# A change to a kernel

A Trainium2 kernel in raw Bass. Each change is traced through the code before it is run; then its result is given, and at the end why.

## The kernel

This version passes the check below. Parts that the changes do not touch are left out, as marked.

~~~python
# ... lines 1 to 3 stand in the diff
ALU = mybir.AluOpType
ACT = mybir.ActivationFunctionType
AX = mybir.AxisListType
F32 = mybir.dt.float32
F32R = mybir.dt.float32r
BF16 = mybir.dt.bfloat16
ds = bass.ds
P = 128
B, L, D = 2, 2048, 256
TOK = B * L
KD = D // P
TPB = 4
BT = TPB * P
NBLK = TOK // BT
NBB = NBLK // B
# ... lines 19 to 25 left out
HEADS, HD = 16, 16
GH = 4
NG = HEADS // GH
NGB = B * NG
KV = 4
# ... lines 31 to 40 left out
NE, FFN = 8, 512
# ... lines 42 to 45 left out
        self.eng, self.sem, self.start, self.n = eng, sem, 0, 0
# ... lines 47 to 57 left out
def front(nc, A, M):
    with ExitStack() as ctx:
        def sb(name, shape, dt=F32):
            return ctx.enter_context(nc.sbuf_tensor(name, shape, dt))
        def sem(name):
            return nc.alloc_semaphore(name)
        NXN = 3
        OWN = 3
        x_in = sb("f_x", [P, NBLK, TPB, D])
        xn = [sb(f"f_xn{s}", [P, TPB, D]) for s in range(NXN)]
# ... lines 68 to 71 left out
        rs = sb("f_rs", [P, NBLK, TPB])
# ... lines 73 to 78 left out
        aug_r = sb("f_augr", [P, NAUG], F32R)
# ... lines 80 to 82 left out
        part = [sb(f"f_part{i}", [P, BT]) for i in range(2)]
        tr = [[M["ps"][2 * i + k] for k in range(KD)] for i in range(2)]
        bu = [M["ps"][4 + i] for i in range(2)]
        ident, xnT, f2, pw, r1, r2 = M["ident"], M["xnT"], M["f2"], M["pw"], M["r1"], M["r2"]
        s_const, s_params = sem("front_consts_loaded"), sem("front_params_loaded")
        s_x = M["s_moved"]
        s_var, s_sd, s_rs = sem("front_var_ready"), sem("front_sd_ready"), sem("front_inverse_ready")
        s_xn, s_xd, s_tr = sem("front_xn_ready"), sem("front_xn_first_ready"), sem("front_transposed")
        s_xnT, s_bu, s_f = sem("front_xnT_ready"), sem("front_bu_ready"), sem("front_bu_scaled")
        s_dve, s_exp, s_arg, s_tanh, s_cf = (sem("front_dve"), sem("front_exp"), sem("front_tanh_arg"),
                                             sem("front_tanh"), sem("front_coefs"))
        s_step, s_pool, s_pw = sem("front_matrix_ready"), sem("front_pool"), sem("front_powers_ready")
        s_aug, s_augr, s_augst = sem("front_aug_loaded"), sem("front_aug_rounded"), sem("front_aug_stored")
        x_d = A["x"].rearrange("b (n p) d -> p (b n) d", p=P)
        block = ctx.enter_context(nc.Block())
        def vector_load(eng, dst, src, done):
            with nc.allow_non_contiguous_dma(reason="a vector, one feature per partition"):
                eng.dma_start(dst, src).then_inc(done, 16)
        @block.sync
        def _(sp):
# ... lines 103 to 109 left out
            for dst, src in ((M["wa"][:, :, :], A["w_qkv"].rearrange("(k p) m -> p k m", p=P)),
# ... lines 111 to 113 left out
                sp.dma_start(dst, src).then_inc(M["s_mid_weights"], 16)
            sp.dma_start(aug[:, :], A["c_aug"]).then_inc(s_aug, 16)
            sp.wait_ge(s_augr, 1)
            sp.dma_start(M["aug_d"].rearrange("r h t -> (r h t)").rearrange("(p n) -> p n", p=P),
                         aug_r[:, :].bitcast(F32)).then_inc(s_augst, 16)
            sp.wait_ge(s_augst, 16)
        @block.gpsimd
        def _(pool):
            g = nc.gpsimd
            ch = Chain(pool, s_pool)
            pool.dma_start(ident[:, :], A["c_ident"]).then_inc(s_const, 16)
# ... lines 125 to 166 left out
        C = {n: cf[:, i:i + 1] for i, n in enumerate(
            ("e", "e1", "step", "G", "A", "sg", "S", "iS", "s2", "al", "z", "th", "c1", "c2"))}
        @block.scalar
        def _(act):
# ... lines 171 to 186 left out
            def take(n):
                b, at = n // NBB, n % NBB * BT
                for k in range(KD):
                    act.wait_ge(s_tr, n * KD + k + 1)
                    nc.scalar.activation(xnT[:, b, k, at:at + BT], tr[n % 2][k][:, :], ACT.Copy).then_inc(s_xnT, 1)
                act.wait_ge(s_bu, n + 1)
                nc.scalar.activation(f2[:, n * BT:(n + 1) * BT], bu[n % 2][:, :], ACT.Copy,
                                     scale=C["c2"]).then_inc(s_f, 1)
            act.wait_ge(s_arg, 1)
            nc.scalar.activation(C["th"], C["z"], ACT.Tanh, scale=1.0 / 1.99).then_inc(s_tanh, 1)
            deviation(0)
            deviation(1)
            act.wait_ge(s_cf, 1)
# ... lines 200 to 231 left out
        def _(dve):
# ... lines 233 to 258 left out
            ch.did(v.tensor_scalar(C["A"], par[:, 2:3], 0.0, None, ALU.max))
# ... lines 260 to 273 left out
            ch.did(v.tensor_copy(pw[:, 0, 2:3], C["iS"]))
            ch.settle()
            dve.sem_inc(s_cf, 1)
            inverse(0)
            statistics(1)
            dve.wait_ge(s_tanh, 1)
            ch.did(v.tensor_scalar(pw[:, 0, 3:4], C["th"], -1.99, 1.0, ALU.mult, ALU.add))
            ch.did(v.tensor_scalar(pw[:, 0, 1:2], C["th"], -1.99, None, ALU.mult))
            ch.settle()
            dve.sem_inc(s_step, 1)
# ... lines 284 to 339 left out
    for name, shape in (("c_mat", [P, D]), ("w_raw", [P, KD, D]), ("wa", [P, KD, 3 * D]), ("ba", [P, 4]),
                        ("bv", [P, D]), ("wb", [P, KD, 2 * D + 3 * KV * HD]), ("cos", [P, L]), ("sin", [P, L]),
                        ("cols", [P, KD, 4])):
        M[name] = ctx.enter_context(nc.sbuf_tensor("m_" + name, shape, F32))
# ... lines 344 to 347 left out
    at = HALF * j + n * HD
# ... lines 349 to 353 left out
        at = HALF * j + n * HD
# ... lines 355 to 357 left out
    at = HALF * j + DOTS
# ... lines 359 to 361 left out
    at, heads = HALF * j + DOTS, slice(j * PAIRS, (j + 1) * PAIRS)
# ... lines 363 to 365 left out
        def sb(name, shape, dt=F32):
            return ctx.enter_context(nc.sbuf_tensor(name, shape, dt))
        def sem(name):
            return nc.alloc_semaphore(name)
        ps, ident, xnT, y = M["ps"], M["ident"], M["xnT"], M["f2"]
        x_in = [sb(f"m_x{s}", [P, TPB, D]) for s in range(2)]
        x1 = [sb(f"m_x1{s}", [P, TPB, D]) for s in range(2)]
# ... lines 373 to 385 left out
        rs = sb("m_rs", [P, 2, TPB])
# ... lines 387 to 395 left out
        part = [sb(f"m_part{m}", [P, 2, BT], F32R) for m in range(NS)]
        s_w = M["s_mid_weights"]
        s_y, s_term = sem("mid_y_ready"), sem("mid_carried")
        s_x = [sem(f"mid_x_loaded{s}") for s in range(2)]
# ... lines 400 to 406 left out
        s_hi, s_xf, s_lo = sem("mid_high_part"), sem("mid_rope_ready"), sem("mid_low_part")
        s_va = sem("mid_v_ready")
        s_st = [sem(f"mid_rows_stored{s}") for s in range(2)]
        s_pst, s_vst = M["s_moved"][:NS], M["s_moved"][NS]
        s_ms, s_rsd = sem("mid_mean_square"), sem("mid_rms_ready")
        s_dve, s_act, s_zero = sem("mid_dve"), sem("mid_act"), sem("mid_zeroed")
        x_d = A["x"].rearrange("b (n p) d -> p (b n) d", p=P)
        x1_d = M["x1_d"].rearrange("(n p) d -> p n d", p=P)
        xn_d = M["xn_d"].rearrange("(n p) d -> p n d", p=P)
# ... lines 416 to 619 left out
                def high(m):
                    n = P if m < 6 else KV * HD
                    if m < 4:
                        act.wait_ge(s_pr, blk * 13 + (m + 1))
                    else:
                        act.wait_ge(s_xf, blk * 3 + (m - 3))
                    act.wait_ge(s_pst[m], blk * 16 + 16)
                    if m < 4:
                        sc.activation(part[m][:, 0, :], ps[BANK[m]][:, :], ACT.Identity,
                                      bias=ba[:, m:m + 1]).then_inc(s_hi, 1)
                    else:
                        sc.activation(part[m][0:n, 0, :], xf[(blk % 2 * NS + m) % 2][0:n, :], ACT.Copy).then_inc(s_hi, 1)
# ... lines 632 to 765 left out
STEPS = 2 * NGB
QB = 512
NQB = L // QB
# ... lines 769 to 771 left out
NPB = 16
# ... lines 773 to 805 left out
    last = [(what, k) for what, k in work if k < whole[what]]
    return first, work, last
def slot_table(work):
    at, held = {}, []
# ... lines 810 to 817 left out
def attention(nc, A, M):
    FILL = 2
    with ExitStack() as ctx:
        def sb(name, shape, dt=F32):
            return ctx.enter_context(nc.sbuf_tensor(name, shape, dt))
        def sem(name):
            return nc.alloc_semaphore(name)
        ps, ident = M["ps"], M["ident"]
# ... lines 826 to 837 left out
        zeros = sb("a_zeros", [P, FILL, DR])
        numbers = sb("a_numbers", [P, TOK // P])
# ... lines 840 to 844 left out
        s_mt = sem("att_max_pair_scored")
        s_md = sem("att_max_tile_reduced")
        s_top = sem("att_row_maxima")
        s_hi = sem("att_max_high_part")
        s_mp = sem("att_max_parts_ready")
        s_rt = sem("att_max_rows_turned")
        s_re = sem("att_max_rows_copied")
        s_mr = [sem(f"att_max_rows_stored{i}") for i in range(NQB)]
        s_sc = sem("att_pair_scored")
# ... lines 854 to 858 left out
        s_os = [sem(f"att_rows_stored{i}") for i in range(2)]
        s_dve = sem("att_dve")
        BEFORE, WORK, LAST = orders()
        HELD = slot_table(WORK)[1]
        HELD += [("pad", 0)] * (-len(HELD) % RING)
        NSC = 2 * NSP
        EX0, PV0, OE0, TT0, TE0, RT0, RE0, MP0, TOP0, MD0 = 16, NPB // GH, 1, 2, NQB, 1, NQB, 1, NQB, 512
        NL = 2 * (2 * NPROD + 2) * 16
        NMR = 2 * 16
        FILLS = 8
# ... lines 869 to 922 left out
        def _(sp):
# ... lines 924 to 946 left out
            def step(t):
                tb = t - NGB if t >= NGB else t
                b, g = tb // NG, tb % NG
                ao = M["ao_d"][t // NGB].rearrange("(k p) c -> p k c", p=P)
                for what, n in work_of(t):
                    if what == "rows":
                        rows(t, n)
                    elif what == "turn":
                        sp.wait_ge(s_te, t * NQB + (n + 1 + TE0))
# ... lines 956 to 961 stand in the diff
        @block.gpsimd
        def _(pool):
            s_z = sem("att_zeroed")
            pool.sem_inc(s_mp, MP0)
            nc.gpsimd.memset(zeros[:, :, :], 0.0).then_inc(s_z, 1)
            pool.dma_start(numbers[:, :], A["c_ids"]).then_inc(s_zs, 16)
            pool.wait_ge(s_z, 1)
            pool.wait_ge(s_zs, 16)
            nc.gpsimd.tensor_copy(zeros[:, :, D], numbers[:, 0:1].to_broadcast([P, FILL])).then_inc(s_z, 1)
            pool.wait_ge(s_z, 2)
            hs = M["hs_d"].rearrange("(n p) d -> p n d", p=P)
            def empty_rows(i):
                pool.dma_start(hs[:, i * FILL:(i + 1) * FILL, :], zeros[:, :, :]).then_inc(s_zs, 16)
            def parts(t, n):
                high, low = (mpart[:, :, c, :].rearrange("p j (h k) -> p j h k", h=PAIRS) for c in range(2))
                top = row_top[:, :, :].rearrange("p (j h) k -> p j h k", j=2)
                pool.wait_ge(s_top, t * NQB + (n + 1 + TOP0))
                pool.wait_ge(s_rt, t * NQB + (n + RT0))
                nothing = zeros[:, 0, 0:4 * GH].rearrange("p (j h k) -> p j h k", j=2, h=PAIRS)
                nc.gpsimd.tensor_tensor(high, top, nothing, ALU.add).then_inc(s_hi, 1)
                pool.wait_ge(s_hi, t * NQB + (n + 1))
                nc.gpsimd.tensor_tensor(low, top, high.bitcast(F32), ALU.subtract).then_inc(s_mp, 1)
            for n in range(AHEAD):
                parts(0, n)
            for i in range(STEPS * FILLS, HSROWS // P // FILL):
                empty_rows(i)
            def step(t):
                for what, n in work_of(t):
                    if what == "rows":
                        parts(t, n)
                    elif what == "score" and (n - SLEAD) % LOAD_EVERY == 1 and (
                            n - SLEAD) // LOAD_EVERY < len(LOADS) and t + 2 < STEPS:
                        pool.wait_ge(s_pv, t * NGR + PV0)
                        pool.wait_ge(s_sc, t * NSP + n)
                        load(pool, t + 2, LOADS[(n - SLEAD) // LOAD_EVERY])
                    elif what == "score" and (n - SLEAD) % FILL_EVERY == 4:
                        empty_rows(t * FILLS + (n - SLEAD) // FILL_EVERY)
# ... lines 999 to 1158 left out
            def step(t):
                work = work_of(t)
                slot_of = slot_table(work)[0]
                for what, n in work:
                    if what == "score":
                        exponentials(t, n, slot_of[what, n])
                    elif what == "rows":
                        rows(t, n, slot_of[what, n] % RING)
                    elif what == "value":
                        qb, kt, _ = SCORES[n * PAIRS]
                        if kt == 4 * qb + 3:
                            act.wait_ge(s_tt, t * NQB + (qb - 2 + 1 + TT0))
                            act.wait_ge(s_pv, t * NGR + (n + 1 + PV0))
                            nc.scalar.activation(o_sb[qb % 2][:, :], ps_o[:, :], ACT.Copy).then_inc(s_oe, 1)
# ... lines 1173 to 1175 left out
        def _(dve):
# ... lines 1177 to 1200 left out
            def step(t):
                work = work_of(t)
                slot_of = slot_table(work)[0]
                for what, n in work:
                    if what == "max":
                        max_pair(t, n, [(slot_of[what, n] + j) % RING for j in range(2)])
                    elif what == "turn":
                        turned = ps[slot_of[what, n] % RING].rearrange("p (j h c) -> p j h c", j=4, h=GH)
                        dve.wait_ge(s_te, t * NQB + (n + TE0))
                        dve.wait_ge(s_tt, t * NQB + (n + 1 + TT0))
                        ch.did(v.reciprocal(rec[:, :, :], turned[:, :, :, HD]))
                        ch.settle()
                        dve.wait_ge(s_os[n % 2], t * (NQB // 2 * 16) + (n // 2 * 16 + 16))
                        v.tensor_tensor(o_row[n % 2][:, :, :].rearrange("p j (h c) -> p j h c", h=GH),
                                        turned[:, :, :, 0:HD],
                                        rec[:, :, :].unsqueeze(3).to_broadcast([P, 4, GH, HD]), ALU.mult
# ... lines 1217 to 1222 stand in the diff
DR = D + 2
HSROWS = NE * TOK + NE * TR
def after(nc, A, M, out):
    with ExitStack() as ctx:
        def sb(name, shape, dt=F32):
            return ctx.enter_context(nc.sbuf_tensor(name, shape, dt))
# ... lines 1229 to 1249 stand in the diff
        first = sb("p_first", [P, TPB])
# ... lines 1251 to 1255 left out
        odds = sb("p_odds", [P, NBLK, TPB])
        den = sb("p_den", [P, TPB])
# ... lines 1258 to 1263 left out
        ids = sb("p_ids", [P, TOK // P])
# ... lines 1265 to 1267 left out
        need, end, count = (sb(f"p_{n}", [P, NE]) for n in ("need", "end", "count"))
# ... lines 1269 to 1277 stand in the diff
        s_h, s_ht, s_hT = sem("post_h_ready"), sem("post_h_turned"), sem("post_hT_ready")
        s_lt, s_lc, s_lx, s_lg = (sem("post_logits_transposed"), sem("post_logits_copied"),
                                  sem("post_logits_turned"), sem("post_logits_ready"))
        s_hk = sem("post_h_kept")
        s_st = [sem(f"post_residual_stored{s}") for s in range(2)]
        s_gap, s_odds = sem("post_logit_gap"), sem("post_odds")
        s_sel, s_pre, s_take = sem("post_experts_chosen"), sem("post_places_counted"), sem("post_places_read")
        s_place, s_sc, s_cnt = sem("post_places_ready"), sem("post_rows_scattered"), sem("post_totals_ready")
        s_dve = sem("post_dve")
        rows = [M["ao_d"][0], M["ao_d"][1], M["x1_d"], M["xn_d"]]
        rows = [d.rearrange("(n p) d -> p n d", p=P) for d in rows]
        out_v = out.rearrange("(n p) d -> p n d", p=P)
        w13_d = A["w13"].rearrange("e (k p) m -> p e k m", p=P)
# ... lines 1291 to 1293 left out
        def _(sp):
            def load(n):
                s = n % 2
                for tile, d in zip((ao[0][s], ao[1][s], x1[s], xn[s]), rows):
                    sp.dma_start(tile[:, :, :], d[:, n * TPB:(n + 1) * TPB, :]).then_inc(s_in[s], 16)
            def store(n):
                sp.dma_start(out_v[:, n * TPB:(n + 1) * TPB, :], res[n % 2][:, :, :]).then_inc(s_st[n % 2], 16)
            def expert(e):
                if e >= 2:
                    sp.wait_ge(M["s_high"], e - 1)
# ... lines 1304 to 1316 stand in the diff
                             (sums[:, 0, :], "c_sums")):
                sp.dma_start(dst, A[src]).then_inc(s_k, 16)
# ... lines 1319 to 1325 left out
            for n in range(NBLK - 2, NBLK):
                sp.wait_ge(s_xp, n + 1)
                store(n)
            for s in range(2):
                sp.wait_ge(s_st[s], NBLK // 2 * 16)
        @block.gpsimd
        def _(pool):
            g = nc.gpsimd
            g.memset(ones[:, :], 1.0).then_inc(s_one, 1)
            g.memset(lgT[:, :], 0.0).then_inc(s_one, 1)
            def scatter(n):
                pool.wait_ge(s_place, n + 1)
                for c in range(2):
# ... lines 1339 to 1362 stand in the diff
                s = n % 2
# ... lines 1364 to 1369 stand in the diff
                            ins = pe.transpose(ps[2 * a + k][:, j * P:(j + 1) * P],
                                               ao[a][s][:, j, k * P:(k + 1) * P], ident[:, :])
# ... lines 1372 to 1382 left out
            def back(n):
# ... lines 1384 to 1390 stand in the diff
                    ins = pe.matmul(ps[2][0:NE, :], gate[:, k, :], h2T[:, k, :],
# ... lines 1392 to 1405 stand in the diff
                pe.matmul(to.rearrange("p (j e) -> p j e", e=NE), ones[:, :],
                          sums[:, n, :].unsqueeze(1).to_broadcast([P, TPB, NE]), start=False, stop=False)
# ... lines 1408 to 1414 left out
            for n in range(NBLK):
                if n + 1 < NBLK:
                    front(n + 1)
# ... lines 1418 to 1426 stand in the diff
        def _(act):
# ... lines 1428 to 1440 left out
            def back(n):
                for k in range(KD):
                    act.wait_ge(s_ht, n * KD + (k + 1))
                    sc.activation(h2T[:, k, :], ps[k][:, :], ACT.Copy).then_inc(s_hT, 1)
                act.wait_ge(s_lt, n + 1)
                sc.activation(lgT[0:NE, :], ps[2][0:NE, :], ACT.Copy).then_inc(s_lc, 1)
# ... lines 1447 to 1449 left out
            def high(e):
                own = M["w13"][:, e * KD:(e + 1) * KD, :]
                act.wait_ge(M["s_w13"][e % 2], e // 2 * 16 + 16)
                sc.activation(own, own.bitcast(F32), ACT.Copy).then_inc(M["s_high"], 1)
            act.wait_ge(s_one, 1)
            turned(0)
            norm(0)
# ... lines 1457 to 1471 stand in the diff
        def _(dve):
# ... lines 1473 to 1475 left out
            def step(ins):
                ch.did(ins)
                ch.settle()
            def residual(n):
                s = n % 2
# ... lines 1481 to 1486 stand in the diff
                    ch.did(v.tensor_tensor(res[s][:, two, :], ps[4 + q].rearrange("p (j d) -> p j d", j=2),
                                           x1[s][:, two, :], ALU.add))
# ... lines 1489 to 1497 left out
                v.tensor_tensor(res[s][:, :, :], res[s][:, :, :], xp[:, :, :], ALU.add).then_inc(s_xp, 1)
            def norm(n):
                dve.wait_ge(s_sq, n + 1)
# ... lines 1501 to 1510 stand in the diff
                dve.wait_ge(s_lx, n + 1)
                v.tensor_copy(lg[:, :, :], ps[3].rearrange("p (j e) -> p j e", j=TPB)[:, :, 0:NE]).then_inc(s_lg, 1)
                dve.wait_ge(s_lg, n + 1)
# ... lines 1514 to 1530 left out
            def places(n):
# ... lines 1532 to 1536 left out
                dve.wait_ge(s_take, n + 1)
                step(v.tensor_reduce(posf[:, :, :], picked[:, :, :, :], AX.X, ALU.add))
                step(v.tensor_copy(pos[:, n, :, :], posf[:, :, :]))
# ... lines 1540 to 1547 stand in the diff
                step(v.tensor_tensor(count[:, :], ps[0][:, 0:NE], start[:, :], ALU.subtract))
                step(v.tensor_tensor(more[:, :, :], count[:, :].unsqueeze(2).to_broadcast([P, NE, PER]),
# ... lines 1550 to 1564 left out
            norm(0)
# ... lines 1566 to 1574 stand in the diff
            logits(NBLK - 1)
# ... lines 1576 to 1581 stand in the diff
            return ctx.enter_context(nc.sbuf_tensor(name, shape, dt))
        def sem(name):
            return nc.alloc_semaphore(name)
        ps, ident, w13, w2, pos = M["ps"], M["ident"], M["w13"], M["w2"], M["pos"]
# ... lines 1586 to 1592 stand in the diff
        y = [sb(f"e_y{r}", [P, D]) for r in range(R)]
        token = [sb(f"e_token{r}", [P, 1], mybir.dt.uint32) for r in range(R)]
        weight = [sb(f"e_weight{r}", [P, 1]) for r in range(R)]
        last = [sb(f"e_last{c}", [P, DR]) for c in range(2)]
        sum0 = sb("e_sum0", [P, D])
        ps_g, ps_u = ps[0:2], ps[2:4]
        ps_t, ps_h, ps_y = ps[4:7]
# ... lines 1600 to 1608 stand in the diff
        s_st = [sem(f"exp_results_stored{r}") for r in range(R)]
        s_add, s_ok = sem("exp_results_added"), sem("exp_addition_landed")
# ... lines 1611 to 1617 stand in the diff
        def _(sp):
            for r in range(R):
                sp.sem_inc(s_st[r], 16)
# ... lines 1621 to 1623 left out
            def load(n, s):
                sp.wait_ge(s_ht, n + 1)
                sp.wait_ge(s_tag, n + 1)
                sp.dma_start(x_in[s][:, :], hs_d[:, ds(rows_of(n), 1), :].rearrange("p o d -> p (o d)")
                             ).then_inc(s_x[s], 16)
# ... lines 1629 to 1641 left out
            sp.wait_ge(s_add, NTILES * 16)
            sp.dma_start(out[0:P, :], sum0[:, :]).then_inc(s_first, 16)
            sp.wait_ge(s_first, STORED)
# ... lines 1645 to 1656 stand in the diff
                    pool.sem_inc(s_ok, 1)
# ... lines 1658 to 1669 stand in the diff
            pe.sem_inc(s_gt, AHEAD)
            pe.sem_inc(s_dn, AHEAD)
            pe.wait_ge(M["s_high"], NE)
# ... lines 1673 to 1682 left out
            def up(n, s):
                e = expert(n)
                pe.wait_ge(s_hT, n + (1 + AHEAD))
# ... lines 1686 to 1695 stand in the diff
# ... lines 1696 to 1733 left out
# ... lines 1734 to 1742 stand in the diff
                nc.scalar.activation(hT[0][s][:, :, :].rearrange("p k t -> p (k t)"), ps_h[:, 0:D],
                                     ACT.Copy).then_inc(s_hi, 1)
# ... lines 1745 to 1767 left out
        def _(dve):
# ... lines 1769 to 1787 left out
            def result(i, n, r):
                dve.wait_ge(s_dn, n + (1 + AHEAD))
# ... lines 1790 to 1799 stand in the diff
# ... lines 1800 to 1822 left out
def program(nc, A, out):
    with ExitStack() as ctx:
        def dram(name, shape, dt=F32):
            return nc.dram_tensor(name, shape, dt).ap()
        M = {"x1_d": dram("x1_rows", (TOK, D)), "xn_d": dram("xn_rows", (TOK, D)),
             "qa_d": dram("qa_parts", (2, B * D, L), F32), "ka_d": dram("ka_parts", (2, B * D, L), F32),
             "qb_d": dram("qb_parts", (2, B * D, L), F32), "kb_d": dram("kb_parts", (2, B * KV * HD, L), F32),
             "aug_d": dram("aug_rows", (2 * SLOPED + 2, HEADS, L), F32),
             "va_d": dram("va_tiles", (TOK, HEADS * VW)), "vb_d": dram("vb_tiles", (TOK, KV * VW)),
             "hs_d": dram("expert_rows", (HSROWS, DR)),
# ... lines 1833 to 1835 left out
        M["ident"] = ctx.enter_context(nc.sbuf_tensor("ident", [P, P], F32))
        with ExitStack() as early:
            def of_both(name, shape, dt):
                return early.enter_context(nc.sbuf_tensor(name, shape, dt))
# ... lines 1840 to 1845 left out
            with ExitStack() as first:
                def sb(name, shape, dt=F32):
                    return first.enter_context(nc.sbuf_tensor(name, shape, dt))
# ... lines 1849 to 1854 left out
                M["s_moved"] = [nc.alloc_semaphore(f"x_loaded_or_parts_stored{n}") for n in range(NBLK)]
# ... lines 1856 to 1861 stand in the diff
# ... lines 1862 to 1865 left out
        M["w13"] = keep("w13", [P, NE * KD, 2 * FFN], F32R)
# ... lines 1867 to 1872 stand in the diff
    import numpy as np
# ... lines 1874 to 1896 left out
    pos = np.arange(L, dtype=np.float32)[None, :]
# ... lines 1898 to 1901 left out
    at = np.arange(HEADS).reshape(NG, PAIRS, 2).transpose(0, 2, 1).reshape(-1)
# ... lines 1903 to 1927 left out
    feed, A = {}, {}
# ... lines 1929 to 1931 left out
        A[name] = nc.dram_tensor(f"in_{name}", a.shape, _mybir.dt.from_np(a.dtype), kind="ExternalInput").ap()
# ... lines 1933 to 1936 left out
~~~

## The check

Each version is built for the chip and then run in the instruction-level simulator with its race detector on. The run must end, and the outputs must be finite and agree with the reference within bounds. A version can fail by a data race, a semaphore race, a deadlock, NaN or inf, wrong values, a read of memory that it has not written, or a refusal by the build. The simulator fills memory that was never written with NaN and refuses most reads of bytes that still belong to an earlier tile. The race detector takes semaphore waits and drains, with what follows from them, as order. Queue order serves between TensorE's matmuls and transposes, except in the row-tile case below; on another engine it does not order a compute instruction's write after an earlier compute instruction's read, whatever the distance. It also counts as data races, when nothing orders them, two engines on one PSUM bank and 32-partition quadrant, reads included; two matmuls from different row tiles of one tiling mode into one bank and quadrant; and two Pool instructions in which different Q7 cores both read or both write the same 16 partitions, the cores being counted from each operand's start partition. A wait on an engine's compute instruction covers its earlier compute instructions. Most reads of SBUF or PSUM bytes last written under another tensor's name are refused, padding included.

## Change 1, to the kernel above

~~~diff
--- before.py
+++ after.py
@@ -1,3 +1,4 @@
+import math
 from contextlib import ExitStack
 import concourse.bass as bass
 from concourse import mybir
@@ -956,6 +957,10 @@
                         sp.dma_start(ao[:, ds(b * KT + n * 4, 4), ds(g * (GH * HD), GH * HD)],
                                      o_row[n % 2][:, :, :]).then_inc(s_os[n % 2], 16)
             for t in range(STEPS):
+                if t == STEPS - 1:
+                    for o in range(2):
+                        sp.wait_ge(s_os[o], (STEPS - 2) * NQB // 2 * 16 + 16)
+                    first_rows(sp, A, M)
                 step(t)
             for o in range(2):
                 sp.wait_ge(s_os[o], STEPS * NQB // 2 * 16 + 16)
@@ -1217,6 +1222,36 @@
                                         ).then_inc(s_te, 1)
             for t in range(STEPS):
                 step(t)
+SBUF_END = 229344
+F32_BYTES = 4
+def at_top(nc, M):
+    at = SBUF_END
+    def place(name, shape, dt=F32):
+        nonlocal at
+        at -= math.prod(shape[1:]) * F32_BYTES
+        return nc.alloc_sbuf_tensor_at(name, shape, dt, offset=at)
+    M["rows0"] = [place(f"t_rows{i}", [P, TPB, D]) for i in range(4)]
+    M["w_post"] = [place(f"t_w{i}", [P, KD, D]) for i in range(2)]
+    M["bo"], M["ln2"], M["gate"] = place("t_bo", [P, D]), place("t_ln2", [P, D]), place("t_gate", [P, KD, NE])
+    M["top"] = at
+    at = SBUF_END
+    M["low"] = place("t_w13low", [P, NE * KD, 2 * FFN], F32R)
+def first_rows(eng, A, M):
+    for tile, d in zip(M["rows0"], (M["ao_d"][0], M["ao_d"][1], M["x1_d"], M["xn_d"])):
+        eng.dma_start(tile[:, :, :], d.rearrange("(n p) d -> p n d", p=P)[:, 0:TPB, :]).then_inc(M["s_in"][0], 16)
+    for dst, src in ((M["w_post"][0][:, :, :], A["w_out"].rearrange("(k p) m -> p k m", p=P)),
+                     (M["w_post"][1][:, :, :], A["wo"].rearrange("(k p) m -> p k m", p=P)),
+                     (M["gate"][:, :, :], A["gate"].rearrange("(k p) m -> p k m", p=P)),
+                     (M["ln2"][:, :], A["ln2"].partition_broadcast(P)),
+                     (M["bo"][:, :], A["b_out"].partition_broadcast(P))):
+        eng.dma_start(dst, src).then_inc(M["s_w_post"], 16)
+def low_slot(e):
+    return (NE - 1) * KD - e * KD
+def low_of(eng, A, M, e):
+    at = low_slot(e)
+    eng.dma_start(M["low"][:, at:at + KD, :].bitcast(F32),
+                  A["w13"].rearrange("e (k p) m -> p e k m", p=P)[:, e, :, :]).then_inc(M["s_moved"][e], 16)
+OWN_LOW = 2
 TR = P
 NTILES = TOK * 2 // TR + NE
 PER = TOK // TR
@@ -1229,21 +1264,18 @@
         def sem(name):
             return nc.alloc_semaphore(name)
         ps, ident, pos = M["ps"], M["ident"], M["pos"]
-        ao = [[sb(f"p_ao{a}{s}", [P, TPB, D]) for s in range(2)] for a in range(2)]
-        x1 = [sb(f"p_x1{s}", [P, TPB, D]) for s in range(2)]
-        xn = [sb(f"p_xn{s}", [P, TPB, D]) for s in range(2)]
+        ao = [[M["rows0"][a], sb(f"p_ao{a}", [P, TPB, D])] for a in range(2)]
+        x1 = [M["rows0"][2], sb("p_x1", [P, TPB, D])]
+        xn = [M["rows0"][3], sb("p_xn", [P, TPB, D])]
         aoT = [sb(f"p_aoT{a}", [P, KD, BT]) for a in range(2)]
-        w = [sb(f"p_w{a}", [P, KD, D]) for a in range(2)]
-        bo = sb("p_bo", [P, D])
+        w, bo, ln2, gate = M["w_post"], M["bo"], M["ln2"], M["gate"]
         xp = sb("p_xp", [P, TPB, D])
         res = [sb(f"p_res{s}", [P, TPB, D]) for s in range(2)]
         sq = sb("p_sq", [P, TPB, D], BF16)
-        h2 = sb("p_h2", [P, TPB, D])
         h2T = sb("p_h2T", [P, KD, BT])
-        row = [[sb(f"p_row{c}{s}", [P, TPB, DR]) for s in range(2)] for c in range(2)]
+        NROW = 3
+        row = [[sb(f"p_row{c}{s}", [P, TPB, DR]) for s in range(NROW)] for c in range(2)]
         ms, msv, sd, rs = (sb(f"p_{n}", [P, TPB]) for n in ("ms", "msv", "sd", "rs"))
-        ln2 = sb("p_ln2", [P, D])
-        gate = sb("p_gate", [P, KD, NE])
         lgT = sb("p_lgT", [P, BT])
         lg, ranked, masked = (sb(f"p_{n}", [P, TPB, NE]) for n in ("lg", "ranked", "masked"))
         top = [sb(f"p_top{c}", [P, TPB]) for c in range(2)]
@@ -1269,9 +1301,9 @@
         past, skip = (sb(f"p_{n}", [P, NTILES, NE]) for n in ("past", "skip"))
         et, sk, tr = (sb(f"p_{n}", [P, NTILES]) for n in ("et", "sk", "tr"))
         tiny = sb("p_tiny", [P, 1])
-        s_w, s_one = sem("post_weights_loaded"), sem("post_ones_and_zeros")
+        s_w, s_one = M["s_w_post"], sem("post_ones_and_zeros")
         s_k = sem("post_consts_loaded")
-        s_in = [sem(f"post_rows_loaded{s}") for s in range(2)]
+        s_in = M["s_in"]
         s_at, s_aoT = sem("post_attention_turned"), sem("post_aoT_ready")
         s_pj, s_xp = sem("post_projected"), sem("post_residual_ready")
         s_sq, s_ms, s_sd = sem("post_squares_summed"), sem("post_mean_square"), sem("post_rms_ready")
@@ -1304,13 +1336,6 @@
                 sp.dma_start(M["w13"][:, e * KD:(e + 1) * KD, :].bitcast(F32), w13_d[:, e, :, :]
                              ).then_inc(M["s_w13"][e % 2], 16)
                 sp.dma_start(M["w2"][:, e * FT:(e + 1) * FT, :], w2_d[:, e, :, :]).then_inc(M["s_w2"], 16)
-            load(0)
-            for dst, src in ((w[0][:, :, :], A["w_out"].rearrange("(k p) m -> p k m", p=P)),
-                             (w[1][:, :, :], A["wo"].rearrange("(k p) m -> p k m", p=P)),
-                             (gate[:, :, :], A["gate"].rearrange("(k p) m -> p k m", p=P)),
-                             (ln2[:, :], A["ln2"].partition_broadcast(P)),
-                             (bo[:, :], A["b_out"].partition_broadcast(P))):
-                sp.dma_start(dst, src).then_inc(s_w, 16)
             load(1)
             for dst, src in ((rank[:, :], "c_rank"), (upper[:, :], "c_upper"), (start[:, :], "c_start"),
                              (ids[:, :], "c_ids"), (steps[:, :, :], "c_steps"), (tiles[:, :], "c_tiles"),
@@ -1339,24 +1364,25 @@
                     for j in range(TPB):
                         pool.indirect_dma_start(
                             out=M["hs_d"], out_offset=bass.IndirectOffsetOnAxis(ap=pos[:, n, c, j:j + 1], axis=0),
-                            in_=row[c][n % 2][:, j, :], in_offset=None).then_inc(s_sc, 16)
+                            in_=row[c][n % NROW][:, j, :], in_offset=None).then_inc(s_sc, 16)
             for n in range(NBLK):
                 if n >= 2:
                     scatter(n - 2)
-                    pool.wait_ge(s_sc, (n - 1) * 2 * TPB * 16)
+                if n >= NROW:
+                    pool.wait_ge(s_sc, (n - NROW + 1) * 2 * TPB * 16)
                 if n == 0:
                     pool.wait_ge(s_k, 7 * 16)
                     pool.wait_ge(s_xp, 1)
                     g.tensor_copy(M["res0"][:, :], res[0][:, 0, :]).then_inc(s_hk, 1)
+                for c in range(2):
+                    g.tensor_copy(row[c][n % NROW][:, :, D], ids[:, n * TPB:(n + 1) * TPB]).then_inc(s_hk, 1)
                 pool.wait_ge(s_h, n + 1)
-                for c in range(2):
-                    g.tensor_copy(row[c][n % 2][:, :, D], ids[:, n * TPB:(n + 1) * TPB]).then_inc(s_hk, 1)
-                    g.tensor_copy(row[c][n % 2][:, :, 0:D], h2[:, :, :]).then_inc(s_hk, 1)
+                g.tensor_copy(row[1][n % NROW][:, :, 0:D], row[0][n % NROW][:, :, 0:D]).then_inc(s_hk, 1)
             for n in range(NBLK - 2, NBLK):
                 scatter(n)
             pool.wait_ge(s_sc, NBLK * 2 * TPB * 16)
         def kept(n):
-            return 1 + 4 * (n + 1)
+            return 1 + 3 * (n + 1)
         @block.tensor
         def _(pe):
             def front(n):
@@ -1364,6 +1390,8 @@
                 pe.wait_ge(s_in[s], (n // 2 + 1) * 64)
                 if n >= 2:
                     pe.wait_ge(s_lg, n - 1)
+                if n >= 3:
+                    pe.wait_ge(s_take, n - 2)
                 for a in range(2):
                     for k in range(KD):
                         for j in range(TPB):
@@ -1384,7 +1412,7 @@
                 pe.wait_ge(s_h, n + 1)
                 for k in range(KD):
                     for j in range(TPB):
-                        ins = pe.transpose(ps[k][:, j * P:(j + 1) * P], h2[:, j, k * P:(k + 1) * P], ident[:, :])
+                        ins = pe.transpose(ps[k][:, j * P:(j + 1) * P], row[0][n % NROW][:, j, k * P:(k + 1) * P], ident[:, :])
                     ins.then_inc(s_ht, 1)
                 pe.wait_ge(s_hT, n * KD + KD)
                 for k in range(KD):
@@ -1392,14 +1420,15 @@
                                     start=(k == 0), stop=(k == KD - 1))
                 ins.then_inc(s_lt, 1)
                 pe.wait_ge(s_lc, n + 1)
-                if n >= 1:
-                    pe.wait_ge(s_take, n)
+                taken = n if n == NBLK - 1 else n - 1
+                if taken >= 1:
+                    pe.wait_ge(s_take, taken)
                 for j in range(TPB):
                     ins = pe.transpose(ps[3][:, j * P:(j + 1) * P], lgT[:, j * P:(j + 1) * P], ident[:, :])
                 ins.then_inc(s_lx, 1)
             def places(n):
                 pe.wait_ge(s_sel, n + 1)
-                pe.wait_ge(s_lg, min(n + 2, NBLK) if n >= NBLK - 1 else n + 1)
+                pe.wait_ge(s_lg, n + 2 if n < NBLK - 2 else n + 1)
                 to = ps[3][:, 0:TPB * NE]
                 chosen = sel[:, n, :, :].rearrange("p j e -> p (j e)")
                 pe.matmul(to, upper[:, :], chosen, start=True, stop=False)
@@ -1418,9 +1447,11 @@
                 if n == 1:
                     pe.wait_ge(s_k, 7 * 16)
                     pe.wait_ge(s_one, 2)
+                if n < NBLK - 1:
+                    back(n)
                 if n >= 1:
                     places(n - 1)
-                back(n)
+            back(NBLK - 1)
             places(NBLK - 1)
             pe.matmul(ps[0][:, 0:NE], ones[:, :], sums[:, NBLK, :], start=True, stop=True).then_inc(s_cnt, 1)
         @block.scalar
@@ -1457,15 +1488,19 @@
             for n in range(NBLK):
                 if n + 1 < NBLK:
                     turned(n + 1)
-                if n >= 1:
-                    high(n - 1)
+                if n < NBLK - 1:
+                    back(n)
                 if n >= 1:
                     odds_of(n - 1)
                     if n + 1 < NBLK:
                         sc.activation(tiny[:, :], ones[:, 0:1], ACT.Sqrt)
-                back(n)
+                    high(n - 1)
                 if n + 1 < NBLK:
                     norm(n + 1)
+                if n == NBLK - 2:
+                    for e in range(OWN_LOW):
+                        low_of(act, A, M, e)
+            back(NBLK - 1)
             odds_of(NBLK - 1)
             high(NE - 1)
         @block.vector
@@ -1481,6 +1516,8 @@
                 dve.wait_ge(s_in[s], (n // 2 + 1) * 64)
                 if n >= 2:
                     dve.wait_ge(s_st[s], n // 2 * 16)
+                if n == 2:
+                    dve.wait_ge(s_hk, 1)
                 dve.wait_ge(s_pj, n * 2 + 1)
                 for q in range(2):
                     two = slice(2 * q, 2 * q + 2)
@@ -1501,10 +1538,10 @@
                 v.tensor_scalar(msv[:, :], ms[:, :], 1.0 / D, LN_EPS, ALU.mult, ALU.add).then_inc(s_ms, 1)
                 dve.wait_ge(s_sd, n + 1)
                 step(v.reciprocal(rs[:, :], sd[:, :]))
-                if n >= 1:
-                    dve.wait_ge(s_hk, kept(n - 1))
+                if n >= NROW:
+                    dve.wait_ge(s_sc, (n - NROW + 1) * 2 * TPB * 16)
                 for j in range(TPB):
-                    ins = v.scalar_tensor_tensor(h2[:, j, :], xp[:, j, :], rs[:, j:j + 1], ln2[:, :],
+                    ins = v.scalar_tensor_tensor(row[0][n % NROW][:, j, 0:D], xp[:, j, :], rs[:, j:j + 1], ln2[:, :],
                                                  ALU.mult, ALU.mult)
                 ins.then_inc(s_h, 1)
             def logits(n):
@@ -1540,8 +1577,8 @@
                 dve.wait_ge(s_odds, n + 1)
                 dve.wait_ge(s_hk, kept(n))
                 step(v.tensor_scalar(den[:, :], odds[:, n, :], 1.0, None, ALU.add))
-                step(v.reciprocal(row[0][n % 2][:, :, D + 1], den[:, :]))
-                v.tensor_tensor(row[1][n % 2][:, :, D + 1], odds[:, n, :], row[0][n % 2][:, :, D + 1],
+                step(v.reciprocal(row[0][n % NROW][:, :, D + 1], den[:, :]))
+                v.tensor_tensor(row[1][n % NROW][:, :, D + 1], odds[:, n, :], row[0][n % NROW][:, :, D + 1],
                                 ALU.mult).then_inc(s_place, 1)
             def table():
                 dve.wait_ge(s_cnt, 1)
@@ -1566,9 +1603,9 @@
             dve.wait_ge(s_k, 7 * 16)
             for n in range(NBLK - 1):
                 residual(n + 1)
+                logits(n)
                 if n >= 1:
                     places(n - 1)
-                logits(n)
                 norm(n + 1)
                 select(n)
             places(NBLK - 2)
@@ -1576,6 +1613,12 @@
             select(NBLK - 1)
             places(NBLK - 1)
             table()
+            for i in range(OWN_LOW * KD):
+                dve.wait_ge(M["s_moved"][i // KD], M["raw"][i // KD])
+                dve.wait_ge(M["s_high"], i // KD + 1)
+                part = M["low"][:, low_slot(i // KD) + i % KD, :]
+                v.tensor_tensor(part, part.bitcast(F32), M["w13"][:, i, :].bitcast(F32),
+                                ALU.subtract).then_inc(M["s_low"], 1)
 def experts(nc, A, M, out):
     with ExitStack() as ctx:
         def sb(name, shape, dt=F32):
@@ -1586,7 +1629,7 @@
         R = 4
         x_in = [sb(f"e_x{s}", [P, DR]) for s in range(2)]
         hT = [[sb(f"e_hT{c}{s}", [P, KD, P], F32R) for s in range(2)] for c in range(2)]
-        low = sb("e_w13low", [P, NE * KD, 2 * FFN], F32R)
+        low = M["low"]
         si = [sb(f"e_silu{s}", [P, FFN]) for s in range(2)]
         g = [sb(f"e_g{s}", [P, FFN]) for s in range(2)]
         gT = [sb(f"e_gT{s}", [P, FT, P]) for s in range(2)]
@@ -1600,9 +1643,7 @@
         s_x = [sem(f"exp_rows_loaded{s}") for s in range(2)]
         s_tag = sem("exp_tokens_kept")
         s_ht, s_hi, s_hT = sem("exp_rows_turned"), sem("exp_hT_high_ready"), sem("exp_hT_ready")
-        s_raw, s_low = M["s_moved"], sem("exp_w13_low_ready")
-        RAW = [M["moved"][e] + 16 for e in range(NE)]
-        w13_d = A["w13"].rearrange("e (k p) m -> p e k m", p=P)
+        s_raw, s_low = M["s_moved"], M["s_low"]
         s_up, s_si, s_g = sem("exp_up_ready"), sem("exp_silu_ready"), sem("exp_product_ready")
         s_gt, s_gT = sem("exp_product_turned"), sem("exp_gT_ready")
         s_dn, s_y = sem("exp_down_ready"), sem("exp_result_weighted")
@@ -1611,7 +1652,6 @@
         s_last, s_first = sem("exp_first_rows_gathered"), sem("exp_first_rows_summed_then_stored")
         SUMMED, STORED = 2, 18
         AHEAD = 2
-        OWN_LOW = 2
         hs_d = M["hs_d"].rearrange("(n p) d -> p n d", p=P)
         block = ctx.enter_context(nc.Block())
         @block.sync
@@ -1645,12 +1685,19 @@
         @block.gpsimd
         def _(pool):
             pool.sem_inc(s_ok, R)
-            pool.wait_ge(s_low, OWN_LOW * KD)
             for i in range(OWN_LOW * KD, NE * KD):
-                pool.wait_ge(s_raw[i // KD], RAW[i // KD])
-                nc.gpsimd.tensor_tensor(low[:, i, :], low[:, i, :].bitcast(F32), w13[:, i, :].bitcast(F32),
+                pool.wait_ge(s_raw[i // KD], M["raw"][i // KD])
+                part = low[:, low_slot(i // KD) + i % KD, :]
+                nc.gpsimd.tensor_tensor(part, part.bitcast(F32), w13[:, i, :].bitcast(F32),
                                         ALU.subtract).then_inc(s_low, 1)
             for n in range(NTILES):
+                if n == NTILES - 1:
+                    for r in range(R):
+                        pool.wait_ge(s_st[r], NTILES // R * 16 + 16)
+                    for c in range(2):
+                        pool.indirect_dma_start(
+                            out=last[c][:, :], out_offset=None, in_=M["hs_d"],
+                            in_offset=bass.IndirectOffsetOnAxis(ap=pos[:, 0, c, 0:1], axis=0)).then_inc(s_last, 16)
                 pool.wait_ge(s_y, n + 1 + AHEAD)
                 if n >= 1:
                     pool.wait_ge(s_add, n * 16)
@@ -1658,12 +1705,6 @@
                 pool.indirect_dma_start(
                     out=out, out_offset=bass.IndirectOffsetOnAxis(ap=token[n % R][:, :], axis=0),
                     in_=y[n % R][:, :], in_offset=None, compute_op=ALU.add).then_inc(s_add, 16)
-            for r in range(R):
-                pool.wait_ge(s_st[r], NTILES // R * 16 + 16)
-            for c in range(2):
-                pool.indirect_dma_start(
-                    out=last[c][:, :], out_offset=None, in_=M["hs_d"],
-                    in_offset=bass.IndirectOffsetOnAxis(ap=pos[:, 0, c, 0:1], axis=0)).then_inc(s_last, 16)
         @block.tensor
         def _(pe):
             pe.sem_inc(s_ht, AHEAD)
@@ -1686,10 +1727,10 @@
                 pe.wait_ge(s_g, n + 1)
                 pe.wait_ge(s_low, e * KD + KD)
                 for k in range(KD):
-                    for c, of in ((0, w13), (0, low), (1, w13)):
+                    for c, of, at in ((0, w13, e * KD + k), (0, low, low_slot(e) + k), (1, w13, e * KD + k)):
                         for part, bank in enumerate((ps_g[s], ps_u[s])):
                             ins = pe.matmul(bank[:, :], hT[c][s][:, k, :],
-                                            of[:, ds(e * KD + k, 1), part * FFN:(part + 1) * FFN].rearrange(
+                                            of[:, ds(at, 1), part * FFN:(part + 1) * FFN].rearrange(
                                                 "p o m -> p (o m)"), start=(k == 0 and c == 0 and of is w13),
                                             stop=(k == KD - 1 and c == 1))
                 ins.then_inc(s_up, 1)
@@ -1734,9 +1775,11 @@
             down(n + 1, 1)
         @block.scalar
         def _(act):
-            for e in range(NE):
-                act.dma_start(low[:, e * KD:(e + 1) * KD, :].bitcast(F32), w13_d[:, e, :, :]).then_inc(s_raw[e], 16)
             act.sem_inc(s_gT, AHEAD)
+            for s in range(2):
+                act.wait_ge(s_x[s], 16)
+            for e in range(OWN_LOW, NE):
+                low_of(act, A, M, e)
             def rows(n, s):
                 act.wait_ge(s_ht, n + (1 + AHEAD))
                 act.wait_ge(s_up, n + 1)
@@ -1790,10 +1833,6 @@
                 dve.wait_ge(s_st[r], i * 16 + 16)
                 dve.wait_ge(s_ok, n + 1)
                 v.tensor_scalar(y[r][:, :], ps_y[:, 0:D], weight[r][:, :], None, ALU.mult).then_inc(s_y, 1)
-            for i in range(OWN_LOW * KD):
-                dve.wait_ge(s_raw[i // KD], RAW[i // KD])
-                v.tensor_tensor(low[:, i, :], low[:, i, :].bitcast(F32), w13[:, i, :].bitcast(F32),
-                                ALU.subtract).then_inc(s_low, 1)
             low_rows(0, 0)
             for n in range(2):
                 tags(0, n, n, n)
@@ -1856,6 +1895,9 @@
                 front(nc, A, M)
                 middle(nc, A, M)
                 M["moved"] = [16 + NBLK * 16] * (NBLK - 1) + [16 + NBLK * 32]
+            at_top(nc, M)
+            M["s_in"] = [nc.alloc_semaphore(f"post_rows_loaded{i}") for i in range(2)]
+            M["s_w_post"] = nc.alloc_semaphore("post_weights_loaded")
             attention(nc, A, M)
         def keep(name, shape, dt=F32):
             return ctx.enter_context(nc.sbuf_tensor(name, shape, dt))
@@ -1867,6 +1909,8 @@
         M["w2"] = keep("w2", [P, NE * FT, D])
         M["s_w13"] = [nc.alloc_semaphore(f"w13_loaded{i}") for i in range(2)]
         M["s_high"], M["s_w2"] = nc.alloc_semaphore("w13_high_ready"), nc.alloc_semaphore("w2_loaded")
+        M["s_low"] = nc.alloc_semaphore("w13_low_ready")
+        M["raw"] = [M["moved"][e] + 16 for e in range(NE)]
         after(nc, A, M, out)
         experts(nc, A, M, out)
 def constants():
~~~

### Trace

1. Diff by hunk.
 - `import math`.
 - Attention sync: waits on `s_os`, then `first_rows` before step 15.
 - `at_top`: fixed-address tiles for `rows0`, `w_post`, `bo`, `ln2`, `gate`, and an overlapping `low`.
 - `after`: `h2` goes, `row` has `NROW = 3` slots, and `s_in`, `s_w` come from `M`.
 - Pool in `after`: the `s_sc` wait is relaxed and `kept` becomes 1 + 3(n+1).
 - PE, ScalarE and DVE in `after`: `back`/`places` and `logits`/`places` are reordered, `taken` is new, and experts 0 and 1 get their low parts here.
 - `experts`: `low_slot`, a shorter DVE and ScalarE prologue, and a moved gather on Pool.
 - `program`: `s_in`, `s_w_post`, `s_low`, `raw`.

2. Addresses. `SBUF_END` is 229344. `rows0` takes 4 × 4096 B: tile 0 at 225248, tile 1 at 221152, tile 2 at 217056, tile 3 at 212960. Then `w_post` takes 4096, `bo` and `ln2` 2048, `gate` 64, so `top` = 206752. `low` takes 65536 B from 163808. `low_slot(0)` = 14 gives 221152..229344, which is `rows0[0]` and `rows0[1]`. `low_slot(1)` = 12 gives 212960..221152, which is `rows0[2]` and `rows0[3]`. Expert 2 reaches down to 204768, over the weights, and is loaded only in `experts`. The attention tensors that might reach 206752 are largely left out, so that total cannot be formed.

3. Are the `ao_d` rows complete when `first_rows` reads them? It reads row groups 0..3, so b = 0, n = 0. Those are written in steps 0..3 and 8..11. At t = 15 the wait is 14·4//2·16+16 = 464. DVE waits `t * (NQB // 2 * 16) + (n // 2 * 16 + 16)` before each rewrite of `o_row`, so each `s_os[o]` has one store in flight. The value 464 therefore means steps 0..13 have landed. Steps 14 and 15 write b = 1, which is disjoint. This read is ordered.

4. May `low_of` for e = 0, 1 overwrite `rows0`? It follows `norm(7)` on ScalarE at n = 6. The last users are PE `front(6)` and DVE `residual(6)`. `turned(6)` consumes the transposes of `front(6)`. The wait inside `norm` is left out, but it squares `xp` of block 7, which comes after `residual(6)`. DVE then waits `M["raw"]` and `s_high` before subtracting. The slots are read under the name `low`, which the DMA wrote whole. No fault shows.

5. Bank 3 in PE order: `front(n+1)`, `back(n)`, `places(n-1)`.
 - n = 1: `front(2)` waits `s_lg` 1; `back(1)` has `taken` 0; `places(0)` waits `s_lg` 2, so `logits(1)` has been read.
 - n = 2: `front(3)` waits `s_lg` 2 and `s_take` 1.
 - n = 4: `back(4)` waits `s_take` 3, and `places(3)` waits `s_lg` 5.
 - n = 7: `places(6)` waits `s_lg` 7, `back(7)` waits `s_take` 7, `places(7)` waits `s_lg` 8.
 Each bank reuse has its wait.

6. Can these orders lock? DVE at n does `residual(n+1)`, `logits(n)`, `places(n-1)`, `norm(n+1)`, `select(n)`. `logits(n)` needs PE `back(n)`, which needs `s_h` n+1 from the previous trip and `s_take` n-1 from the previous `places`. `places(n-1)` on PE needs `s_sel` n and `s_lg` n+1, both earlier on DVE. It also needs `odds_of(n-1)`, which follows `back(n)` on ScalarE, and `kept(n-1)` = 1+3n. Pool gives 1+2+1 = 4 for n = 0, then three per block, so the constants agree. `high(n-1)` now stands later, but still depends on no load beyond n+1. No cycle appears in the printed lines.

7. Row slots, now three. `row[0][n % NROW]` is written directly by `norm(n)`. For n = 3 it reuses slot 0. PE's transposes of block 0 are covered by `logits(0)`, which waited `s_lx`. Pool's copy is covered by `kept(0)`. The scatters of block 0 read slot 0 too, so what covers them? DVE: `dve.wait_ge(s_sc, (n - NROW + 1) * 2 * TPB * 16)` = 128. Pool at n = 3: the same 128.

8. Count `s_sc` by hand. `scatter(0)` is issued at Pool n = 2: 8 indirect DMAs of 16, total 128. The old code waited (n-1)·128 = 128 at once, with nothing else in flight. The new guard `if n >= NROW` skips that wait at n = 2. At n = 3 Pool first runs `scatter(1)`, which waits only `s_place` 2, and issues 8 more DMAs on the same `s_sc`. Only then does Pool wait 128. So up to 16 DMAs worth 256 are in flight, and the wait asks for half.

9. Does anything hold `scatter(1)` back until `scatter(0)` has landed? Between them stand the ids copies, `s_h` 3, the row copy and `s_place` 2. None depends on `s_sc`. DVE runs `places(1)`, which gives `s_place` 2, before `norm(3)` and its wait, so on DVE too the second group may already be in flight. The Trainium skill's DMA page (Bandwidth & Descriptors) says two DMAs sharing one semaphore can fill the count for each other because the engines finish independently, and asks for one semaphore per in-flight slot. It also says that nothing orders DMAs across the 16 engines. So 128 may be made of increments from `scatter(1)` while part of `scatter(0)` still reads slot 0.

10. Middle and last trips repeat it. n = 5: `scatter(3)` is issued, the wait is 384, and up to 512 is possible. n = 7: `scatter(5)` is issued, the wait is 640, with 768 possible. The final waits ask for the full 1024 and are sound. Other streams of the kernel use one semaphore per slot: `s_in`, `s_st`, `s_os`, `s_x`. `s_sc` alone is now cut below what is in flight.

11. Remaining places. `residual(2)` waits `s_hk` 1 before rewriting `res[0]`, which protects the `res0` copy. In `experts`, `act.wait_ge(s_x[s], 16)` is reached by the first load into each slot; the second is issued only after PE consumed the first. The Pool gather before tile 71's add waits 304 on each `s_st`. The issuing stores are left out, and nothing printed ties them to that add. `s_low` gets 4 from DVE in `after`, then Pool's 28 after the block, so there is no mix if the block end orders them.

12. Weighing. The one fault found is the partial wait on `s_sc`, met first at Pool n = 3 or DVE `norm(3)`. It is a wait that increments of two different scatter groups can meet, and the overwritten slot 0 would be its data-race consequence. It is structural rather than a matter of timing. The doubt is whether the detector takes DMAs of one Pool queue as finishing in order, in which case the version would pass. The forecast is a semaphore race.

Verdict before the run: it fails with a semaphore race (chance of passing: 36 in 100).

### Result

The version failed with a semaphore race.

~~~text
SemaphoreRace: Pool (I-31424) waits for semaphore $232 post_rows_scattered >= 128, which can be met by Pool (I-31372) (incremented it to 16), Pool (I-31375) (incremented it to 32), Pool (I-31378) (incremented it to 48), Pool (I-31381) (incremented it to 64), Pool (I-31384) (incremented it to 80), Pool (I-31387) (incremented it to 96), Pool (I-31390) (incremented it to 112), Pool (I-31393) (incremented it to 128) and also by Pool (I-31401) (incremented it to 144), Pool (I-31404) (incremented it to 160), Pool (I-31407) (incremented it to 176), Pool (I-31410) (incremented it to 192), Pool (I-31413) (incremented it to 208), Pool (I-31416) (incremented it to 224), Pool (I-31419) (incremented it to 240), Pool (I-31422) (incremented it to 256): on hardware the wait may pass after either.
~~~

## Trying a fix

Steps 8 and 9 found it: I-31424 is Pool's wait at n = 3, I-31372 to I-31393 are `scatter(0)`, I-31401 to I-31422 `scatter(1)`. Waiting before `scatter(n - 2)` orders the groups, also for DVE, without another semaphore.

~~~diff
--- before.py
+++ after.py
@@ -1367,8 +1367,8 @@
                             in_=row[c][n % NROW][:, j, :], in_offset=None).then_inc(s_sc, 16)
             for n in range(NBLK):
+                if n >= NROW:
+                    pool.wait_ge(s_sc, (n - NROW + 1) * 2 * TPB * 16)
                 if n >= 2:
                     scatter(n - 2)
-                if n >= NROW:
-                    pool.wait_ge(s_sc, (n - NROW + 1) * 2 * TPB * 16)
                 if n == 0:
                     pool.wait_ge(s_k, 7 * 16)
~~~

At n = 3 the count 128 can come only from `scatter(0)`; `scatter(1)` follows the wait. The same holds up to 640 at n = 7, and for DVE's equal counts in `norm`. The last wait counts all 1024. No wait gains a dependency on later work, so no lock appears. The remaining risk is a second fault in the reordered banks or the overlapping `low` tile that this race hid. Chance of passing: 80 in 100.

The patched version passed the check.

The run confirms that with the patch the waits on `s_sc` pass the check, and no second fault shows; the patched version was not run on a chip. The patch cures the fault but orders more than three slots need: inside the loop `scatter(n - 2)` now waits for `scatter(n - 3)`, so two groups no longer overlap there. "orders the groups" fails for the tail: `scatter(5)` to `scatter(7)` may still overlap, under the full 1024.

## Why change 1 failed

The deciding rule is on the Trainium skill's DMA page and in the message: DMAs in flight that share a semaphore can fill the count for each other, and nothing orders the engines. Before the change, Pool waited right after each `scatter(n - 2)`, so one group was in flight inside the loop; the full count covered the last two. By the same page a chip would be exposed to the failing version: `norm(3)` or the ids copy could overwrite `row` slot 0 while `scatter(0)` still reads it (not run).

The trace in hindsight. Steps 8 and 9 decided it and hold. Step 11 is false in "Pool's 28": the loop runs from `OWN_LOW * KD` = 4 to `NE * KD` = 16, so Pool adds 12. Step 12's doubt is settled for this wait: the detector does not take the increments of `scatter(0)` and `scatter(1)` on `s_sc` as landing in order, though both groups are on one Pool queue. Steps 2, 4 and 11 leaned on left-out lines: the attention sizes, the wait inside `norm`, and the stores on `s_st`. The message names none of those places, and the patched version leaves them as they were and passes.

To carry over. When a wait on a DMA semaphore is relaxed to allow another group in flight, count every increment that may be issued before the wait passes. One that the wait does not count is safe where it is ordered after the wait, or after the increments that the wait counted. In the patched version `scatter(1)` may be issued before DVE reaches its wait for 128 in `norm(3)`, and that wait is sound because Pool issues `scatter(1)` only after the same 128. Where neither order holds, the wait has to count those increments too, each slot in flight needs its own semaphore, or the next group has to be issued after the counted one has landed.
